# A change to a kernel

A Trainium2 kernel in raw Bass. Each change is traced through the code before it is run; then its result is given, and at the end why.

## The inputs

The reference program's inputs, by name, type and shape:

~~~text
x: float32 [8, 2048, 64]
adj: float32 [8, 2048, 2048]
nodemask: float32 [8, 2048]
L0_gnn_U: float32 [2048, 16]
L0_gnn_w_scale: float32 []
L1_gnn_W0: float32 [64, 128]
L1_gnn_b0: float32 [128]
L1_gnn_W1: float32 [128, 128]
L1_gnn_b1: float32 [128]
L1_gnn_W2: float32 [128, 128]
L1_gnn_b2: float32 [128]
L1_gnn_Wout: float32 [128, 64]
L1_gnn_bout: float32 [64]
L2_gnn_weight: float32 [64, 64]
L2_gnn_bias: float32 [64]
L3_gnn_weight: float32 [64, 64]
L3_gnn_bias: float32 [64]
L3_gnn_gamma: float32 [64]
L3_gnn_beta: float32 [64]
~~~

## The kernel

This version passes the check below. Parts that the changes do not touch are left out, as marked.

~~~python
import concourse.bass as bass
from concourse import mybir
from contextlib import ExitStack
F32 = mybir.dt.float32
F16 = mybir.dt.float16
BF16 = mybir.dt.bfloat16
ALU = mybir.AluOpType
ACT = mybir.ActivationFunctionType
AX = mybir.AxisListType
P = 128
B, N, C, H = 8, 2048, 64, 128
T = N // P
TP = T // 2
W = 512
HALF = T // 2
Q = N // W
TQ = W // P
R = 16
NC_ = T * C
LAYERS = 3
LN_EPS = 1e-5
DEG_EPS = 1e-12
BN_EPS = 1e-5
NORM_FLOOR = 1e-12
def build(nc, x_in, adj, mask_in, ut, wscale, w0, w1, w2, wout, l2w, l3w, b0, b1, b2, bout, l2b, l3b,
          gamma, beta, ident_in, fold_in, pick_in, out):
    ctx = ExitStack()
    with ctx:
        def sb(name, shape, dt=F32):
            return ctx.enter_context(nc.sbuf_tensor(name, shape, dt))
        def sem(name):
            return ctx.enter_context(nc.semaphore(name))
        def sems(name, n):
            return [sem(f"{name}{i}") for i in range(n)]
        y_all = nc.dram_tensor("y_all", (B, P, NC_), F32).ap()
        x3_all = nc.dram_tensor("x3_all", (B, P, NC_), F32).ap()
# ... lines 37 to 43 left out
        ht = sb("ht", [P, N])
# ... lines 45 to 66 left out
        deg = sb("deg", [P, 2, 2])
        half_neg = sb("half_neg", [P, HALF])
        d = sb("d", [P, T])
        wd = sb("wd", [P, T])
        mean = sb("mean", [P, T])
        rstd = sb("rstd", [P, 2, T])
        w0row = rows[:, 0, 0:H]
        tmp = rows[:, :, :].rearrange("p a w -> p (a w)")
        sq = gate[:, :, :].rearrange("p a w -> p (a w)")
        ysq = ht[:, 0:NC_]
        k_slot = pair[:, :, :, :].rearrange("p s h n -> p s (h n)").bitcast(F32)
        acc = ctx.enter_context(nc.psum_tensor("acc", [P, Q, W], F32))
        side = ctx.enter_context(nc.psum_tensor("side", [P, 2, 2, W], F32))
        turn, uu = side[:, :, 0, :], side[:, :, 1, :]
        consts_in = sem("consts_in")
        const_made = sem("const_made")
        b0_in = sem("b0_in")
        u_step = sem("u_step")
        col_in = sems("col_in", Q)
# ... lines 86 to 106 left out
        proj = sem("proj")
# ... lines 108 to 116 left out
        e_sum = sem("e_sum")
        res_step = sem("res_step")
        res_done = sem("res_done")
        cent_sum = sem("cent_sum")
        cent_mean = sem("cent_mean")
        cent_x = sem("cent_x")
        e_sq = sem("e_sq")
        e_var = sem("e_var")
        e_veps = sem("e_veps")
        e_rstd = sem("e_rstd")
        e_x = sem("e_x")
        x_hi = sem("x_hi")
        x_lo = sem("x_lo")
        y_bias = sem("y_bias")
        y_sq = sem("y_sq")
        y_var = sem("y_var")
        y_floor = sem("y_floor")
        y_rstd = sem("y_rstd")
        y_done = sem("y_done")
# ... lines 136 to 146 left out
        EPI = 3
        HC = HALF * C
        def half(ap, h):
            return ap[:, h * HC:(h + 1) * HC]
        def tiles(ap, h):
            return half(ap, h).rearrange("p (t c) -> p t c", c=C)
        def spread(ap, h):
            return ap[:, h * HALF:(h + 1) * HALF].unsqueeze(2).broadcast_to([P, HALF, C])
        def over_tiles(ap, n, w):
            return ap.unsqueeze(1).broadcast_to([P, n, w])
        def at_q(part_, i, q):
            return at[:, part_, bass.ds(i, 1), q * W:(q + 1) * W].rearrange("p a w -> p (a w)")
        def natural(e, h):
            bank = acc[:, h, :] if e == 3 else turn[:, h, :]
            return bank.rearrange("p (t c) -> p t c", c=C)
        def ring_block(s, q):
            return row_ring[:, q, :] if s == 0 else col_ring[:, q, :, :].rearrange("p t c -> p (t c)")
        PRODS = Q - 1 + Q
        N_CONSTS = 1 + P // R + 6 + 6 + 2 + 5 + 1 + 1
        W0_STEP = 14
        U_STEPS = W0_STEP + 3 * 4
        FINAL_MU = 1 + B + 3
        FINAL_HEAD = FINAL_MU + 3 * B + 3
        FINAL_STEPS = 10
        OPEN = 1
        OPEN_K = 2
        def start_at_one(eng, *opened):
            for s in opened:
                eng.sem_inc(s, OPEN)
        block = ctx.enter_context(nc.Block())
        @block.sync
        def _(sp):
            def blocks(b, i, col_free, row_free):
                for q in range(Q):
                    for free, count in col_free:
                        sp.wait_ge(free[q], count)
                    sp.dma_start(col_ring[:, q, :, :],
                                 adj[bass.ds(b, 1), q * W:(q + 1) * W, bass.ds(i * P, P)]
                                 .rearrange("a (t p) c -> p (a t) c", p=P)).then_inc(col_in[q], 16)
                    for free, count in row_free:
                        sp.wait_ge(free[q], count)
                    sp.dma_start(row_ring[:, q, :], row_block(b, i, q)).then_inc(row_in[q], 16)
            def row_block(b, i, q):
                return adj[bass.ds(b, 1), bass.ds(i * P, P), q * W:(q + 1) * W].rearrange("a p c -> p (a c)")
            with sp.Fori(0, B) as b:
                last = [(row_lo, b * T + OPEN)]
                blocks(b, 0, last, last)
                sp.wait_ge(x3_out, (b + 1) * 16)
                sp.wait_ge(x_lo, b * 6 + OPEN)
                sp.dma_start(x[:, :], x_in[bass.ds(b, 1), :, :].rearrange("a p n -> p (a n)")).then_inc(x_in_done, 16)
                with sp.Fori(1, T) as i:
                    blocks(b, i, [(turned, b * T + i + OPEN)], [(row_used, b * T + i + OPEN)])
                for s in range(2):
                    for q in range(Q):
                        sp.wait_ge((row_used if s == 0 else turned)[q], (b + 1) * T + OPEN)
                        sp.dma_start(ring_block(s, q), row_block(b, s, q)).then_inc((row_in if s == 0 else col_in)[q], 16)
                with sp.Fori(1, TP) as jj:
                    for s in range(2):
                        for q in range(Q):
                            sp.wait_ge(row_lo[q], b * T + jj * 2 + s - 1 + OPEN)
                            sp.dma_start(ring_block(s, q), row_block(b, jj * 2 + s, q))\
                              .then_inc((row_in if s == 0 else col_in)[q], 16)
            yf = at[:, 0, 0:8, :].rearrange("p a n -> p (a n)").bitcast(F32)
            xf = at[:, 0, 8:16, :].rearrange("p a n -> p (a n)").bitcast(F32)
            sp.wait_ge(y_out, 16 * (B + 1))
            sp.wait_ge(x3_out, 16 * (B + 1))
            sp.wait_ge(at_used, B * T + T)
            for b in range(B):
                sp.dma_start(yf[:, b * NC_:(b + 1) * NC_], y_all[b]).then_inc(fy_in[b], 16)
            for b in range(B):
                sp.dma_start(xf[:, b * NC_:(b + 1) * NC_], x3_all[b]).then_inc(fx_in[b], 16)
            for b in range(B):
                sp.wait_ge(f_dve, FINAL_HEAD + FINAL_STEPS * (b + 1))
                sp.dma_start(out[b], xf[:, b * NC_:(b + 1) * NC_]).then_inc(f_out, 16)
            sp.wait_ge(f_out, 16 * B)
        @block.tensor
        def _(pe):
            def unit(b, i, q):
                n = b * T + i
                pe.wait_ge(col_in[q], (b * (T + TP) + i + 1) * 16)
                before, more = (q + 2) % Q, int(q >= 2)
                pe.wait_ge(at_lo[before], n + more + OPEN)
                for t in range(TQ):
                    mm = nc.tensor.transpose(turn[:, q % 2, t * P:(t + 1) * P], col_ring[:, q, t, :], ident[:, :])
                mm.then_inc(turned[q], 1)
                pe.wait_ge(gated[before], n + more + OPEN)
                nc.tensor.matmul(uu[:, q % 2, :], ul[:, bass.ds(i * P, P)], ur[:, q * W:(q + 1) * W],
                                 start=True, stop=True).then_inc(uu_done[q], 1)
            def k_product(n, s, q, first=False, last=False):
                pe.wait_ge(v_done, n + 1)
                mm = nc.tensor.matmul(acc[0:C, q, :], v[:, s, :], k_slot[:, s, q * W:(q + 1) * W],
                                      start=first, stop=last)
                mm.then_inc(k_used[q], 1)
            def project(e, weights, c):
                k = C if e == 0 else P
                for t in range(c * TQ, (c + 1) * TQ):
                    mm = nc.tensor.matmul(natural(e, t // HALF)[:, t % HALF, :], ht[0:k, t * P:(t + 1) * P],
                                          weights, start=True, stop=True)
                if c % 2:
                    mm.then_inc(proj, 1)
            def project_all(e, b, weights):
                for c in range(Q):
                    pe.wait_ge(evac, (b * 4 + e) * Q + (Q if e == 3 else c + 1))
                    project(e, weights, c)
            def hidden(b, c):
                pe.wait_ge(evac, (b * 4 + 1) * Q + c + 1)
                nc.tensor.matmul(uu[:, c % 2, :], w0s[:, :], ht[:, c * W:(c + 1) * W], start=True, stop=True)\
                  .then_inc(hid_mm, 1)
            def messages(b, k, c):
# ... lines 256 to 263 left out
                mm.then_inc(msg_mm, 1)
            def agg_step(b, k, c, j, start=False, stop=False):
                s = k - 1
                hi = pair[:, s, 0, bass.ds(j * P, P)]
                lo = pair[:, s, 1, bass.ds(j * P, P)]
                nc.tensor.matmul(acc[:, c, :], hi, at_q(0, j, c), start=start, stop=False)
                nc.tensor.matmul(acc[:, c, :], hi, at_q(1, j, c), start=False, stop=False)
                return nc.tensor.matmul(acc[:, c, :], lo, at_q(0, j, c), start=False, stop=stop)
            def aggregate(b, k, c):
                agg_step(b, k, c, 0, start=True)
                with pe.Fori(1, T - 1, 2) as j:
                    agg_step(b, k, c, j)
                    agg_step(b, k, c, j + 1)
                agg_step(b, k, c, T - 1, stop=True).then_inc(agg, 1)
            def aggregate_tiles(b, k, c, g):
                for j in range(g * TQ, (g + 1) * TQ):
                    mm = agg_step(b, k, c, j, start=(j == 0), stop=(j == T - 1))
                if g == Q - 1:
                    mm.then_inc(agg, 1)
            def first_aggregates(b, k, between):
# ... lines 284 to 290 left out
                for g in range(2, Q):
                    pe.wait_ge(msg_lo, (b * 2 + k - 1) * Q + g + 1)
                    for c in range(2):
                        aggregate_tiles(b, k, c, g)
            def x_step(i, c, h, start=False, stop=False):
                xi = xs[:, bass.ds(i, 1), :].rearrange("p a c -> p (a c)")
                return nc.tensor.matmul(acc[:, c, :], xi, at_q(h, i, c), start=start, stop=stop)
            def x_steps(c, lo, hi):
# ... lines 299 to 305 left out
                if hi == T:
                    for k in range(2):
                        x_step(T - 1, c + k, 0)
                        x_step(T - 1, c + k, 1, stop=True).then_inc(agg, 1)
            def row_product(b, i, s, first=False, last=False):
                for q in range(Q):
                    pe.wait_ge(row_lo[q], b * T + i + 1 + OPEN)
# ... lines 313 to 318 left out
                mm.then_inc(slot_used[s], 1)
            def at_product(i, first=False):
                for q in range(Q):
                    x_step(i, q, 0, start=first)
                    mm = x_step(i, q, 1)
                mm.then_inc(at_used, 1)
            def at_products(lo, hi):
                with pe.Fori(lo, hi) as i:
                    at_product(i)
            def layer_3(b, more):
                pe.wait_ge(x_lo, b * 6 + 5 + OPEN)
                at_product(0, first=True)
                at_products(1, 4)
                if more:
                    for q in range(Q):
                        unit(b + 1, 0, q)
                at_products(4, 8)
                pe.wait_ge(x_lo, b * 6 + 6 + OPEN)
                at_product(8)
                if more:
                    for q in range(Q):
                        unit(b + 1, 1, q)
                at_products(9, T)
                for t in range(T):
                    mm = nc.tensor.matmul(acc[:, t // TQ, t % TQ * P:(t % TQ + 1) * P], xs[:, t, :], ident16[:, :],
                                          start=False, stop=(t % TQ == TQ - 1))
                    if t % TQ == TQ - 1:
                        mm.then_inc(prod, 1)
                project_all(3, b, l3ws[:, :])
                if more:
                    pe.wait_ge(y_bias, (b + 1) * 2 + OPEN)
            def two_stripes(b, jj, first):
                n = b * T + jj * 2
                for q, (s, before) in enumerate(((0, 2), (0, 2), (1, 1), (1, 1))):
                    unit(b, jj * 2, q)
                    k_product(n - before, s, (q + 2) % Q, first=(first and before == 2))
                for q, (s, before) in enumerate(((1, 2), (1, 2), (0, 1), (0, 1))):
                    unit(b, jj * 2 + 1, q)
                    k_product(n + 1 - before, s, (q + 2) % Q)
            def layers_0_to_2(b):
                n = b * T
                k_product(n, 0, 0, first=True)
                k_product(n, 0, 1, first=True)
                two_stripes(b, 1, True)
                with pe.Fori(2, TP) as jj:
                    two_stripes(b, jj, False)
                for q in (2, 3):
                    k_product(n + T - 2, 0, q)
                for q in range(Q):
                    k_product(n + T - 1, 1, q, last=True)
                pe.wait_ge(at_lo[3], (b + 1) * T + OPEN)
                project_all(0, b, fold[:, :])
                pe.wait_ge(x_lo, b * 6 + 1 + OPEN)
                pe.wait_ge(gated[3], (b + 1) * T + OPEN)
                x_steps(0, 0, HALF)
                pe.wait_ge(x_lo, b * 6 + 2 + OPEN)
                x_steps(0, HALF, T)
                x_steps(2, 0, HALF)
                hidden(b, 0)
                hidden(b, 1)
                x_steps(2, HALF, HALF + 3)
                messages(b, 1, 0)
                messages(b, 1, 1)
                x_steps(2, HALF + 3, T)
                first_aggregates(b, 1, [[lambda: hidden(b, 2), lambda: hidden(b, 3)],
                                        [lambda: messages(b, 1, 2), lambda: messages(b, 1, 3)]])
                aggregate(b, 1, 2)
                messages(b, 2, 0)
                messages(b, 2, 1)
                aggregate(b, 1, 3)
                messages(b, 2, 2)
                first_aggregates(b, 2, [[lambda: messages(b, 2, 3)], []])
                aggregate(b, 2, 2)
                pe.wait_ge(msg_f, (b + 1) * 2 * Q)
                for c in range(Q):
                    if c == 2:
                        aggregate(b, 2, 3)
                    pe.wait_ge(relu, (b * LAYERS + 2) * Q + c + 1)
                    project(1, wouts[:, :], c)
                pe.wait_ge(x_lo, b * 6 + 3 + OPEN)
                row_product(b, 0, 0, first=True)
                row_product(b, 1, 1)
                with pe.Fori(1, TP // 2) as jj:
                    row_product(b, jj * 2, 0)
                    row_product(b, jj * 2 + 1, 1)
                pe.wait_ge(x_lo, b * 6 + 4 + OPEN)
                row_product(b, HALF, 0)
                row_product(b, HALF + 1, 1)
                with pe.Fori(TP // 2 + 1, TP - 1) as jj:
                    row_product(b, jj * 2, 0)
                    row_product(b, jj * 2 + 1, 1)
                row_product(b, T - 2, 0)
                row_product(b, T - 1, 1, last=True)
                project_all(2, b, l2ws[:, :])
            start_at_one(pe, *turned, *slot_used)
            for used in k_used:
                pe.sem_inc(used, OPEN_K)
            pe.sem_inc(at_used, T)
            pe.wait_ge(u_step, W0_STEP - 1)
            pe.wait_ge(const_made, 1)
            for i in range(2):
                for q in range(Q):
                    unit(0, i, q)
            pe.wait_ge(b0_in, 32)
            pe.wait_ge(u_step, U_STEPS)
            with pe.Fori(0, B - 1) as b:
                layers_0_to_2(b)
                layer_3(b, True)
            layers_0_to_2(B - 1)
            layer_3(B - 1, False)
            yf = at[:, 0, 0:8, :].rearrange("p a n -> p (a n)").bitcast(F32)
            sqf = at[:, 1, 0:8, :].rearrange("p a n -> p (a n)").bitcast(F32)
            pe.wait_ge(f_dve, 1)
            pe.wait_ge(const_made, 2)
            nc.tensor.matmul(turn[:, 0, 0:1], all_ones[:, :], d[:, 0:1], start=True, stop=True).then_inc(f_pe, 1)
            for b in range(B):
                pe.wait_ge(f_dve, 2 + b)
# ... lines 436 to 448 left out
        def _(act):
            def head(b, i, q):
                n = b * T + i
                act.wait_ge(turned[q], n + 1 + OPEN)
                if q == 0:
                    act.wait_ge(at_used, n + 1)
                nc.scalar.activation(at_q(0, i, q), turn[:, q % 2, :], ACT.Copy).then_inc(at_hi[q], 1)
                act.wait_ge(uu_done[q], n + 1)
                act.wait_ge(k_done[(q + 2) % Q], n + int(q >= 2) + OPEN)
                nc.scalar.activation(gate[:, q % 2, :], uu[:, q % 2, :], ACT.Sigmoid).then_inc(gated[q], 1)
            def k_sum(n, s, q):
                act.wait_ge(k_done[q], n + 1 + OPEN)
                k = k_slot[:, s, q * W:(q + 1) * W]
                nc.scalar.activation(k, k, ACT.Copy, accum_out=part[:, s, q:q + 1]).then_inc(k_summed, 1)
            def pair_of_stripes(b, jj, last):
                for s in range(2):
                    i = jj * 2 + s
                    head(b, i, 1)
                    head(b, i, 2)
                    k_sum(b * T + i, s, 0)
                    head(b, i, 3)
                    if not (last and s == 1):
                        head(b, i + 1, 0)
                    k_sum(b * T + i, s, 2)
            def norm_steps(b, e):
                for h in range(2):
                    act.wait_ge(e_sum, b * 2 * EPI + 2 * e + h + 1)
                    nc.scalar.activation(half(sq, h), half(tmp, h), ACT.Square).then_inc(e_sq, 1)
            def x_high(b, e):
                keep = C - 1 if e == 0 else C
                for h in range(2):
                    act.wait_ge(e_x, b * 2 * EPI + 2 * e + h + 1)
                    nc.scalar.activation(xs[:, h * HALF:(h + 1) * HALF, 0:keep], tiles(x, h)[:, :, 0:keep], ACT.Copy)\
                      .then_inc(x_hi, 1)
            def evacuate(b, e, c):
                if e == 0:
                    act.wait_ge(k_used[c], (b + 1) * T + OPEN_K)
                elif e == 1:
                    act.wait_ge(agg, b * LAYERS * Q + c + 1)
                elif e == 2:
                    if c < Q - 1:
                        act.wait_ge(prod, b * PRODS + c + 1)
                    else:
                        act.wait_ge(slot_used[1], (b + 1) * TP + OPEN)
                else:
                    act.wait_ge(prod, b * PRODS + Q - 1 + c + 1)
                rows_ = slice(0, C if e == 0 else P)
                nc.scalar.activation(ht[rows_, c * W:(c + 1) * W], acc[rows_, c, :], ACT.Copy).then_inc(evac, 1)
            def rectify(b, k, c):
                if k == 0:
                    act.wait_ge(hid_mm, b * Q + c + 1)
                else:
                    act.wait_ge(agg, (b * LAYERS + k) * Q + c + 1)
                nc.scalar.activation(ht[:, c * W:(c + 1) * W], uu[:, c % 2, :] if k == 0 else acc[:, c, :],
                                     ACT.Relu).then_inc(relu, 1)
            def message_high(b, k, c):
                act.wait_ge(msg_f, (b * 2 + k - 1) * Q + c + 1)
                nc.scalar.activation(pair[:, k - 1, 0, c * W:(c + 1) * W], rows[:, c % 2, :], ACT.Copy).then_inc(msg_hi, 1)
            def row_high(b, jj, s, q):
                act.wait_ge((row_in if s == 0 else col_in)[q], (b * (T + TP) + T + jj + 1) * 16)
                if q == 0:
                    act.wait_ge(agg, (b * LAYERS + 2 + s) * Q)
                    act.wait_ge(slot_used[s], b * TP + jj + OPEN)
                nc.scalar.activation(pair[:, s, 0, q * W:(q + 1) * W], ring_block(s, q), ACT.Copy).then_inc(row_hi[q], 1)
            def layers_0_to_2(b):
                head(b, 2, 0)
                with act.Fori(1, TP - 1) as jj:
                    pair_of_stripes(b, jj, False)
                pair_of_stripes(b, TP - 1, True)
                for c in range(Q):
                    evacuate(b, 0, c)
                norm_steps(b, 0)
                x_high(b, 0)
                for c in range(0, Q, 2):
                    evacuate(b, 1, c)
                    evacuate(b, 1, c + 1)
                    rectify(b, 0, c)
                    rectify(b, 0, c + 1)
                    message_high(b, 1, c)
                    message_high(b, 1, c + 1)
                rectify(b, 1, 0)
                rectify(b, 1, 1)
                rectify(b, 1, 2)
                message_high(b, 2, 0)
                message_high(b, 2, 1)
                rectify(b, 1, 3)
                message_high(b, 2, 2)
                message_high(b, 2, 3)
                for q in range(Q):
                    row_high(b, 0, 0, q)
                for c in range(Q):
                    rectify(b, 2, c)
                norm_steps(b, 1)
                x_high(b, 1)
                for q in range(Q):
                    row_high(b, 0, 1, q)
                with act.Fori(1, TP) as jj:
                    for s in range(2):
                        for q in range(Q):
                            row_high(b, jj, s, q)
                for c in range(Q):
                    evacuate(b, 2, c)
                norm_steps(b, 2)
                x_high(b, 2)
                act.dma_start(x3_all[bass.ds(b, 1), :, :].rearrange("a p n -> p (a n)"), x[:, :]).then_inc(x3_out, 16)
            def layer_3(b, more):
                if more:
                    head(b + 1, 0, 0)
                    pair_of_stripes(b + 1, 0, True)
                for c in range(Q):
                    evacuate(b, 3, c)
                act.wait_ge(proj, (b + 1) * 8)
                for h in range(2):
                    act.wait_ge(y_bias, b * 2 + h + 1 + OPEN)
                    nc.scalar.activation(half(ysq, h), half(y, h), ACT.Square).then_inc(y_sq, 1)
                act.wait_ge(y_done, b * 2 + 2)
                act.dma_start(y_all[bass.ds(b, 1), :, :].rearrange("a p n -> p (a n)"), y[:, :]).then_inc(y_out, 16)
            start_at_one(act, *gated)
            act.sem_inc(x3_out, 16)
            act.sem_inc(y_out, 16)
            act.dma_start(pick[:, :], pick_in).then_inc(consts_in, 16)
            for g in range(P // R):
                act.dma_start(ht[g * R:(g + 1) * R, :], ut).then_inc(consts_in, 16)
            for dst, src in ((ident, ident_in), (fold, fold_in), (w1s, w1), (w2s, w2), (wouts, wout), (mask, mask_in)):
                act.dma_start(dst[:, :], src).then_inc(consts_in, 16)
# ... lines 574 to 579 left out
            for n, v in enumerate((bout, l2b, l3b, gamma, beta)):
                act.dma_start(cbias[:, n, :], v.partition_broadcast(P)).then_inc(consts_in, 16)
            act.dma_start(wsc[:, :], wscale.partition_broadcast(P)).then_inc(consts_in, 16)
            act.dma_start(w0row, w0[C - 1, :].partition_broadcast(P)).then_inc(consts_in, 16)
            act.wait_ge(consts_in, N_CONSTS * 16)
            nc.scalar.activation(ident16[:, :], ident[:, :], ACT.Copy).then_inc(const_made, 1)
            head(0, 0, 0)
            pair_of_stripes(0, 0, True)
            act.wait_ge(u_step, W0_STEP)
            for h in range(2):
                act.dma_start(w0s[(h + 1) * C - 1:(h + 1) * C, :], b0.rearrange("(a h) -> a h", a=1)).then_inc(b0_in, 16)
            with act.Fori(0, B - 1) as b:
                layers_0_to_2(b)
                layer_3(b, True)
            layers_0_to_2(B - 1)
            layer_3(B - 1, False)
            xf = at[:, 0, 8:16, :].rearrange("p a n -> p (a n)").bitcast(F32)
            sqf = at[:, 1, 0:8, :].rearrange("p a n -> p (a n)").bitcast(F32)
            with act.Fori(0, B) as b:
                act.wait_ge(f_dve, FINAL_HEAD + FINAL_STEPS * b + 7)
                nc.scalar.activation(sqf[:, bass.ds(b * NC_, NC_)], xf[:, bass.ds(b * NC_, NC_)], ACT.Square)\
                  .then_inc(f_act, 1)
        @block.vector
        def _(dve):
            def unit(b, jj, s, q):
                i = jj * 2 + s
                n = b * T + i
                dve.wait_ge(row_in[q], (b * (T + TP) + i + 1) * 16)
                dve.wait_ge(at_hi[q], n + 1)
                if q == 0:
                    dve.wait_ge(slot_used[s], b * TP + OPEN)
                dve.wait_ge(k_used[q], n - 1 + OPEN_K)
                k = k_slot[:, s, q * W:(q + 1) * W]
                nc.vector.tensor_tensor(k, row_ring[:, q, :], turn[:, q % 2, :], ALU.add).then_inc(row_used[q], 1)
                nc.vector.tensor_tensor(at_q(1, i, q), turn[:, q % 2, :], at_q(0, i, q), ALU.subtract)\
                  .then_inc(at_lo[q], 1)
                if q % 2:
                    dve.wait_ge(row_used[q], n + 1 + OPEN)
                    dve.wait_ge(gated[q], n + 1 + OPEN)
                    nc.vector.scalar_tensor_tensor(k, k, 1.0, gate[:, 1, :], ALU.mult, ALU.mult,
                                                   accum_out=part[:, s, q:q + 1]).then_inc(k_done[q], 1)
            def degree(n, s):
                for q in (1, 3):
                    dve.wait_ge(k_done[q], n + 1 + OPEN)
                dve.wait_ge(k_summed, (n + 1) * 2)
                nc.vector.tensor_reduce(deg[:, s, 0:1], part[:, s, :], AX.X, ALU.add).then_inc(deg_sum, 1)
                dve.wait_ge(deg_sum, n + 1)
                nc.vector.tensor_scalar(deg[:, s, 1:2], deg[:, s, 0:1], 0.5, DEG_EPS, ALU.mult, ALU.max)\
                  .then_inc(deg_done, 1)
            def centre_x(b):
                dve.wait_ge(x_in_done, (b + 1) * 16)
                nc.vector.tensor_reduce(mean[:, :], x[:, :].rearrange("p (t c) -> p t c", c=C), AX.X, ALU.add)\
                  .then_inc(cent_sum, 1)
                dve.wait_ge(cent_sum, b + 1)
                nc.vector.tensor_scalar(mean[:, :], mean[:, :], -1.0 / C, None, ALU.mult).then_inc(cent_mean, 1)
                dve.wait_ge(cent_mean, b + 1)
                for h in range(2):
                    ins = nc.vector.tensor_tensor(tiles(res, h), tiles(x, h), spread(mean, h), ALU.add)
                ins.then_inc(cent_x, 1)
            def norm(b, e):
                nth = b * 2 * EPI + 2 * e + 1
                for h in range(2):
                    dve.wait_ge(proj, b * 8 + 2 * e + h + 1)
                    if e == 0:
                        nc.vector.tensor_tensor(tiles(tmp, h), natural(e, h), spread(wd, h), ALU.mult).then_inc(e_scaled, 1)
                    elif e == 1:
                        m = mask[:, bass.ds(b * T + h * HALF, HALF)].unsqueeze(2).broadcast_to([P, HALF, C])
                        nc.vector.tensor_tensor(tiles(tmp, h), natural(e, h), m, ALU.mult).then_inc(e_scaled, 1)
                    if e < 2:
                        dve.wait_ge(e_scaled, b * 4 + 2 * e + h + 1)
                    if e == 0:
                        dve.wait_ge(cent_x, b + 1)
                    elif h == 0:
                        dve.wait_ge(res_done, b * 2 + e)
                    nc.vector.tensor_tensor(half(tmp, h), half(tmp, h) if e < 2 else turn[:, h, :], half(res, h),
                                            ALU.add).then_inc(e_sum, 1)
                for h in range(2):
                    r = rstd[:, 0, h * HALF:(h + 1) * HALF]
                    dve.wait_ge(e_sq, nth + h)
                    nc.vector.tensor_reduce(r, tiles(sq, h), AX.X, ALU.add).then_inc(e_var, 1)
                    dve.wait_ge(e_var, nth + h)
                    nc.vector.tensor_scalar(r, r, 1.0 / C, LN_EPS, ALU.mult, ALU.add).then_inc(e_veps, 1)
                for h in range(2):
                    dve.wait_ge(e_rstd, nth + h)
                    nc.vector.tensor_tensor(tiles(x, h), tiles(tmp, h), spread(rstd[:, 1, :], h), ALU.mult).then_inc(e_x, 1)
            def x_low(b, e):
                keep = C - 1 if e == 0 else C
                for h in range(2):
                    dve.wait_ge(x_hi, b * 6 + 2 * e + h + 1)
                    s = slice(h * HALF, (h + 1) * HALF)
                    if e == 0:
                        nc.vector.memset(xs[:, s, C - 1:C], 1.0)
                        nc.vector.memset(xs[:, s, P - 1:P], 0.0)
                    nc.vector.tensor_tensor(xs[:, s, C:C + keep], tiles(x, h)[:, :, 0:keep], xs[:, s, 0:keep],
                                            ALU.subtract).then_inc(x_lo, 1)
            def message(b, k, c):
                n = (b * 2 + k - 1) * Q + c
                dve.wait_ge(msg_mm, n + 1)
                nc.vector.tensor_tensor(rows[:, c % 2, :].rearrange("p (t h) -> p t h", h=H),
                                        turn[:, c % 2, :].rearrange("p (t h) -> p t h", h=H),
                                        over_tiles(bias[:, k - 1, :], TQ, H), ALU.add).then_inc(msg_f, 1)
                dve.wait_ge(msg_f, n + 1)
                dve.wait_ge(msg_hi, n + 1)
                cols = slice(c * W, (c + 1) * W)
                nc.vector.tensor_tensor(pair[:, k - 1, 1, cols], rows[:, c % 2, :], pair[:, k - 1, 0, cols],
                                        ALU.subtract).then_inc(msg_lo, 1)
            def row_low(b, i, s, q):
                dve.wait_ge(row_hi[q], b * T + i + 1)
                cols = slice(q * W, (q + 1) * W)
                nc.vector.tensor_tensor(pair[:, s, 1, cols], ring_block(s, q), pair[:, s, 0, cols], ALU.subtract)\
                  .then_inc(row_lo[q], 1)
            def stripe(b, jj, s):
                for q in range(Q):
                    unit(b, jj, s, q)
                degree(b * T + jj * 2 + s, s)
            def layers_0_to_2(b):
                with dve.Fori(1, TP) as jj:
                    for s in range(2):
                        stripe(b, jj, s)
                dve.wait_ge(v_done, (b + 1) * T)
                nc.vector.tensor_scalar(wd[:, :], d[:, :], wsc[:, :], 0.5, ALU.mult, ALU.mult).then_inc(wd_done, 1)
                dve.wait_ge(wd_done, b + 1)
                norm(b, 0)
                x_low(b, 0)
                for k in range(1, LAYERS):
                    for c in range(Q):
                        message(b, k, c)
                for q in range(Q):
                    row_low(b, 0, 0, q)
                norm(b, 1)
                x_low(b, 1)
                for q in range(Q):
                    row_low(b, 1, 1, q)
                with dve.Fori(1, TP) as jj:
                    for s in range(2):
                        for q in range(Q):
                            row_low(b, jj * 2 + s, s, q)
                norm(b, 2)
                x_low(b, 2)
            def layer_3(b, more):
                if more:
                    centre_x(b + 1)
                    for s in range(2):
                        stripe(b + 1, 0, s)
                for h in range(2):
                    dve.wait_ge(proj, b * 8 + 6 + h + 1)
                    if h == 0:
                        dve.wait_ge(y_out, (b + 1) * 16)
                    nc.vector.tensor_tensor(tiles(y, h), natural(3, h), over_tiles(cbias[:, 2, :], HALF, C),
                                            ALU.add).then_inc(y_bias, 1)
                for h in range(2):
                    r = rstd[:, 0, h * HALF:(h + 1) * HALF]
                    dve.wait_ge(y_sq, b * 2 + h + 1)
                    nc.vector.tensor_reduce(r, tiles(ysq, h), AX.X, ALU.add).then_inc(y_var, 1)
                    dve.wait_ge(y_var, b * 2 + h + 1)
                    nc.vector.tensor_scalar(r, r, NORM_FLOOR ** 2, None, ALU.max).then_inc(y_floor, 1)
                for h in range(2):
                    dve.wait_ge(y_rstd, b * 2 + h + 1)
                    nc.vector.tensor_tensor(tiles(y, h), tiles(y, h), spread(rstd[:, 1, :], h), ALU.mult)\
                      .then_inc(y_done, 1)
            start_at_one(dve, *row_used, *row_lo, *at_lo, k_done[1], k_done[3], x_lo, y_bias)
            u = [0]
            def u_next(ins):
                u[0] += 1
                ins.then_inc(u_step, 1)
                dve.wait_ge(u_step, u[0])
            u_next(nc.vector.memset(ones[:, :], 1.0))
            u_next(nc.vector.memset(half_neg[:, :], -0.5))
            dve.wait_ge(consts_in, N_CONSTS * 16)
            u1 = pair[:, 0, 0, :].bitcast(BF16)
            u_next(nc.vector.tensor_copy(u1, ht[:, :]))
            for lr, dst in ((0, ul), (1, ur)):
                u_next(nc.vector.tensor_scalar(dst[:, :], u1, pick[:, 3 * lr:3 * lr + 1], None, ALU.mult))
            for n in (1, 2):
                u_next(nc.vector.tensor_tensor(ht[:, :], ht[:, :], u1, ALU.subtract))
                u_next(nc.vector.tensor_copy(u1, ht[:, :]))
                for lr, dst in ((0, ul), (1, ur)):
                    u_next(nc.vector.scalar_tensor_tensor(dst[:, :], u1, pick[:, 3 * lr + n:3 * lr + n + 1],
                                                          dst[:, :], ALU.mult, ALU.add))
            u_next(nc.vector.tensor_tensor(w0s[:, :], w0s[:, :], w0row, ALU.subtract))
            for w in (wouts[:, :], l2ws[:, :], cbias[:, 0, :], cbias[:, 1, :]):
                u_next(nc.vector.tensor_reduce(csum[:, 0:1], w, AX.X, ALU.add))
                u_next(nc.vector.tensor_scalar(csum[:, 1:2], csum[:, 0:1], -1.0 / C, None, ALU.mult))
                u_next(nc.vector.tensor_scalar(w, w, csum[:, 1:2], None, ALU.add))
            assert u[0] == U_STEPS
            centre_x(0)
            for s in range(2):
                stripe(0, 0, s)
            with dve.Fori(0, B - 1) as b:
                layers_0_to_2(b)
                layer_3(b, True)
            layers_0_to_2(B - 1)
            layer_3(B - 1, False)
            yf = at[:, 0, 0:8, :].rearrange("p a n -> p (a n)").bitcast(F32)
            xf = at[:, 0, 8:16, :].rearrange("p a n -> p (a n)").bitcast(F32)
            sqf = at[:, 1, 0:8, :].rearrange("p a n -> p (a n)").bitcast(F32)
            step = [0]
            def link(ins, wait=True):
                step[0] += 1
                ins.then_inc(f_dve, 1)
                if wait:
                    dve.wait_ge(f_dve, step[0])
            def graph(ap, b):
                return ap[:, bass.ds(b * NC_, NC_)]
            def graph_tiles(ap, b):
                return graph(ap, b).rearrange("p (t c) -> p t c", c=C)
            def graph_mask(b):
                return mask[:, bass.ds(b * T, T)].unsqueeze(2).broadcast_to([P, T, C])
# ... lines 788 to 808 left out
            for b in range(B):
# ... lines 810 to 819 left out
                dve.wait_ge(f_act, b + 1)
                link(nc.vector.tensor_reduce(r, graph_tiles(sqf, b), AX.X, ALU.add))
                link(nc.vector.tensor_scalar(r, r, 1.0 / C, LN_EPS, ALU.mult, ALU.add))
                dve.wait_ge(f_pool, b + 2)
                link(nc.vector.tensor_tensor(graph_tiles(xf, b), graph_tiles(xf, b),
                                             rstd[:, 1, :].unsqueeze(2).broadcast_to([P, T, C]), ALU.mult))
        @block.gpsimd
        def _(pool):
            def k_even(n, s, q):
                pool.wait_ge(row_used[q], n + 1 + OPEN)
                pool.wait_ge(gated[q], n + 1 + OPEN)
                k = k_slot[:, s, q * W:(q + 1) * W]
                nc.gpsimd.tensor_tensor(k, k, gate[:, 0, :], ALU.mult).then_inc(k_done[q], 1)
            start_at_one(pool, k_done[0], k_done[2])
            pool.wait_ge(u_step, 2)
            def stripe(b, jj, s):
                n = b * T + jj * 2 + s
                k_even(n, s, 0)
                k_even(n, s, 2)
                di = d[:, bass.ds(jj * 2 + s, 1)]
                pool.wait_ge(deg_done, n + 1)
                nc.gpsimd.tensor_tensor(di, deg[:, s, 1:2], half_neg[:, 0:1], ALU.pow).then_inc(d_done, 1)
                pool.wait_ge(d_done, n + 1)
                pool.wait_ge(x_in_done, (b + 1) * 16)
                pool.wait_ge(k_used[3], n - 1 + OPEN_K)
                nc.gpsimd.tensor_tensor(v[:, s, :], x[:, bass.ds((jj * 2 + s) * C, C)],
                                        di.broadcast_to([P, C]), ALU.mult).then_inc(v_done, 1)
            def deviation(b, e):
                for h in range(2):
                    r = slice(h * HALF, (h + 1) * HALF)
                    pool.wait_ge(e_veps, b * 2 * EPI + 2 * e + h + 1)
                    nc.gpsimd.tensor_tensor(rstd[:, 1, r], rstd[:, 0, r], half_neg[:, :], ALU.pow).then_inc(e_rstd, 1)
            def residual(b, e):
                pool.wait_ge(e_x, b * 2 * EPI + 2 * e)
                all_tiles = res[:, :].rearrange("p (t c) -> p t c", c=C)
                bias_e = over_tiles(cbias[:, e - 1, :], T, C)
                if e == 1:
                    m = mask[:, bass.ds(b * T, T)].unsqueeze(2).broadcast_to([P, T, C])
                    nc.gpsimd.tensor_tensor(all_tiles, bias_e, m, ALU.mult).then_inc(res_step, 1)
                    pool.wait_ge(res_step, b + 1)
                    nc.gpsimd.tensor_tensor(res[:, :], res[:, :], x[:, :], ALU.add).then_inc(res_done, 1)
                else:
                    nc.gpsimd.tensor_tensor(all_tiles, x[:, :].rearrange("p (t c) -> p t c", c=C), bias_e,
                                            ALU.add).then_inc(res_done, 1)
            def layers_0_to_2(b):
                with pool.Fori(1, TP) as jj:
                    for s in range(2):
                        stripe(b, jj, s)
                deviation(b, 0)
                residual(b, 1)
                deviation(b, 1)
                residual(b, 2)
                deviation(b, 2)
            def layer_3(b, more):
                if more:
                    for s in range(2):
                        stripe(b + 1, 0, s)
                for h in range(2):
                    r = slice(h * HALF, (h + 1) * HALF)
                    pool.wait_ge(y_floor, b * 2 + h + 1)
                    nc.gpsimd.tensor_tensor(rstd[:, 1, r], rstd[:, 0, r], half_neg[:, :], ALU.pow).then_inc(y_rstd, 1)
            for s in range(2):
                stripe(0, 0, s)
            with pool.Fori(0, B - 1) as b:
                layers_0_to_2(b)
                layer_3(b, True)
            layers_0_to_2(B - 1)
            layer_3(B - 1, False)
            pool.wait_ge(f_dve, FINAL_HEAD - 1)
            nc.gpsimd.tensor_tensor(ht[:, 3 * C:4 * C], ht[:, 2 * C:3 * C], half_neg[:, 0:1].broadcast_to([P, C]), ALU.pow).then_inc(f_pool, 1)
            with pool.Fori(0, B) as b:
                pool.wait_ge(f_dve, FINAL_HEAD + FINAL_STEPS * b + 9)
                nc.gpsimd.tensor_tensor(rstd[:, 1, :], rstd[:, 0, :], half_neg[:, 0:1].broadcast_to([P, T]), ALU.pow).then_inc(f_pool, 1)
def kernel(x, adj, nodemask, L0_gnn_U, L0_gnn_w_scale, L1_gnn_W0, L1_gnn_b0, L1_gnn_W1, L1_gnn_b1, L1_gnn_W2,
           L1_gnn_b2, L1_gnn_Wout, L1_gnn_bout, L2_gnn_weight, L2_gnn_bias, L3_gnn_weight, L3_gnn_bias,
# ... lines 895 to 905 left out
    def a(v):
        return np.ascontiguousarray(np.asarray(v))
# ... lines 908 to 920 left out
    args = {n: nc.dram_tensor(n, v.shape, mybir.dt.from_np(v.dtype), kind="ExternalInput").ap()
            for n, v in arrays.items()}
    out = nc.dram_tensor("out", (B, P, NC_), F32, kind="ExternalOutput").ap()
# ... lines 924 to 928 left out
~~~

## The check

Each version is built for the chip and then run in the instruction-level simulator with its race detector on. The run must end, and the outputs must be finite and agree with the reference within bounds. A version can fail by a data race, a semaphore race, a deadlock, NaN or inf, wrong values, a read of memory that it has not written, or a refusal by the build. The simulator fills memory that was never written with NaN and refuses most reads of bytes that still belong to an earlier tile.

## Change 1, to the kernel above

~~~diff
--- before.py
+++ after.py
@@ -73,7 +73,6 @@
         w0row = rows[:, 0, 0:H]
         tmp = rows[:, :, :].rearrange("p a w -> p (a w)")
         sq = gate[:, :, :].rearrange("p a w -> p (a w)")
-        ysq = ht[:, 0:NC_]
         k_slot = pair[:, :, :, :].rearrange("p s h n -> p s (h n)").bitcast(F32)
         acc = ctx.enter_context(nc.psum_tensor("acc", [P, Q, W], F32))
         side = ctx.enter_context(nc.psum_tensor("side", [P, 2, 2, W], F32))
@@ -123,6 +122,7 @@
         e_sq = sem("e_sq")
         e_var = sem("e_var")
         e_veps = sem("e_veps")
+        e_inverse = sem("e_inverse")
         e_rstd = sem("e_rstd")
         e_x = sem("e_x")
         x_hi = sem("x_hi")
@@ -346,22 +346,24 @@
                         mm.then_inc(prod, 1)
                 project_all(3, b, l3ws[:, :])
                 if more:
-                    pe.wait_ge(y_bias, (b + 1) * 2 + OPEN)
-            def two_stripes(b, jj, first):
+                    two_stripes(b + 1, 1, first=True)
+            def two_stripes(b, jj, first=False, wait_y=True):
                 n = b * T + jj * 2
                 for q, (s, before) in enumerate(((0, 2), (0, 2), (1, 1), (1, 1))):
                     unit(b, jj * 2, q)
+                    if first and q == 0:
+                        if wait_y:
+                            pe.wait_ge(y_bias, b * 2 + OPEN)
+                        k_product(n - 2, 0, 0, first=True)
+                        k_product(n - 2, 0, 1, first=True)
                     k_product(n - before, s, (q + 2) % Q, first=(first and before == 2))
                 for q, (s, before) in enumerate(((1, 2), (1, 2), (0, 1), (0, 1))):
                     unit(b, jj * 2 + 1, q)
                     k_product(n + 1 - before, s, (q + 2) % Q)
             def layers_0_to_2(b):
                 n = b * T
-                k_product(n, 0, 0, first=True)
-                k_product(n, 0, 1, first=True)
-                two_stripes(b, 1, True)
                 with pe.Fori(2, TP) as jj:
-                    two_stripes(b, jj, False)
+                    two_stripes(b, jj)
                 for q in (2, 3):
                     k_product(n + T - 2, 0, q)
                 for q in range(Q):
@@ -419,6 +421,7 @@
             for i in range(2):
                 for q in range(Q):
                     unit(0, i, q)
+            two_stripes(0, 1, first=True, wait_y=False)
             pe.wait_ge(b0_in, 32)
             pe.wait_ge(u_step, U_STEPS)
             with pe.Fori(0, B - 1) as b:
@@ -474,6 +477,10 @@
                 for h in range(2):
                     act.wait_ge(e_sum, b * 2 * EPI + 2 * e + h + 1)
                     nc.scalar.activation(half(sq, h), half(tmp, h), ACT.Square).then_inc(e_sq, 1)
+                for h in range(2):
+                    r = slice(h * HALF, (h + 1) * HALF)
+                    act.wait_ge(e_inverse, b * 2 * EPI + 2 * e + h + 1)
+                    nc.scalar.activation(rstd[:, 1, r], rstd[:, 0, r], ACT.Sqrt).then_inc(e_rstd, 1)
             def x_high(b, e):
                 keep = C - 1 if e == 0 else C
                 for h in range(2):
@@ -511,8 +518,7 @@
                     act.wait_ge(slot_used[s], b * TP + jj + OPEN)
                 nc.scalar.activation(pair[:, s, 0, q * W:(q + 1) * W], ring_block(s, q), ACT.Copy).then_inc(row_hi[q], 1)
             def layers_0_to_2(b):
-                head(b, 2, 0)
-                with act.Fori(1, TP - 1) as jj:
+                with act.Fori(2, TP - 1) as jj:
                     pair_of_stripes(b, jj, False)
                 pair_of_stripes(b, TP - 1, True)
                 for c in range(Q):
@@ -557,10 +563,13 @@
                     pair_of_stripes(b + 1, 0, True)
                 for c in range(Q):
                     evacuate(b, 3, c)
-                act.wait_ge(proj, (b + 1) * 8)
+                if more:
+                    head(b + 1, 2, 0)
                 for h in range(2):
                     act.wait_ge(y_bias, b * 2 + h + 1 + OPEN)
-                    nc.scalar.activation(half(ysq, h), half(y, h), ACT.Square).then_inc(y_sq, 1)
+                    nc.scalar.activation(half(tmp, h), half(y, h), ACT.Square).then_inc(y_sq, 1)
+                if more:
+                    pair_of_stripes(b + 1, 1, False)
                 act.wait_ge(y_done, b * 2 + 2)
                 act.dma_start(y_all[bass.ds(b, 1), :, :].rearrange("a p n -> p (a n)"), y[:, :]).then_inc(y_out, 16)
             start_at_one(act, *gated)
@@ -586,6 +595,8 @@
             head(0, 0, 0)
             pair_of_stripes(0, 0, True)
             act.wait_ge(u_step, W0_STEP)
+            head(0, 2, 0)
+            pair_of_stripes(0, 1, False)
             for h in range(2):
                 act.dma_start(w0s[(h + 1) * C - 1:(h + 1) * C, :], b0.rearrange("(a h) -> a h", a=1)).then_inc(b0_in, 16)
             with act.Fori(0, B - 1) as b:
@@ -601,12 +612,12 @@
                   .then_inc(f_act, 1)
         @block.vector
         def _(dve):
-            def unit(b, jj, s, q):
+            def unit(b, jj, s, q, first=False):
                 i = jj * 2 + s
                 n = b * T + i
                 dve.wait_ge(row_in[q], (b * (T + TP) + i + 1) * 16)
                 dve.wait_ge(at_hi[q], n + 1)
-                if q == 0:
+                if first and q == 0:
                     dve.wait_ge(slot_used[s], b * TP + OPEN)
                 dve.wait_ge(k_used[q], n - 1 + OPEN_K)
                 k = k_slot[:, s, q * W:(q + 1) * W]
@@ -659,6 +670,8 @@
                     nc.vector.tensor_reduce(r, tiles(sq, h), AX.X, ALU.add).then_inc(e_var, 1)
                     dve.wait_ge(e_var, nth + h)
                     nc.vector.tensor_scalar(r, r, 1.0 / C, LN_EPS, ALU.mult, ALU.add).then_inc(e_veps, 1)
+                    dve.wait_ge(e_veps, nth + h)
+                    nc.vector.reciprocal(r, r).then_inc(e_inverse, 1)
                 for h in range(2):
                     dve.wait_ge(e_rstd, nth + h)
                     nc.vector.tensor_tensor(tiles(x, h), tiles(tmp, h), spread(rstd[:, 1, :], h), ALU.mult).then_inc(e_x, 1)
@@ -688,14 +701,17 @@
                 cols = slice(q * W, (q + 1) * W)
                 nc.vector.tensor_tensor(pair[:, s, 1, cols], ring_block(s, q), pair[:, s, 0, cols], ALU.subtract)\
                   .then_inc(row_lo[q], 1)
-            def stripe(b, jj, s):
-                for q in range(Q):
+            def stripe(b, jj, s, first=False, start=False):
+                unit(b, jj, s, 0, first=first)
+                if not start:
+                    degree(b * T + jj * 2 + s - 1, 1 - s)
+                for q in range(1, Q):
                     unit(b, jj, s, q)
-                degree(b * T + jj * 2 + s, s)
             def layers_0_to_2(b):
-                with dve.Fori(1, TP) as jj:
+                with dve.Fori(2, TP) as jj:
                     for s in range(2):
                         stripe(b, jj, s)
+                degree((b + 1) * T - 1, 1)
                 dve.wait_ge(v_done, (b + 1) * T)
                 nc.vector.tensor_scalar(wd[:, :], d[:, :], wsc[:, :], 0.5, ALU.mult, ALU.mult).then_inc(wd_done, 1)
                 dve.wait_ge(wd_done, b + 1)
@@ -720,19 +736,23 @@
                 if more:
                     centre_x(b + 1)
                     for s in range(2):
-                        stripe(b + 1, 0, s)
+                        stripe(b + 1, 0, s, first=True, start=(s == 0))
                 for h in range(2):
                     dve.wait_ge(proj, b * 8 + 6 + h + 1)
                     if h == 0:
                         dve.wait_ge(y_out, (b + 1) * 16)
                     nc.vector.tensor_tensor(tiles(y, h), natural(3, h), over_tiles(cbias[:, 2, :], HALF, C),
                                             ALU.add).then_inc(y_bias, 1)
+                if more:
+                    stripe(b + 1, 1, 0)
                 for h in range(2):
                     r = rstd[:, 0, h * HALF:(h + 1) * HALF]
                     dve.wait_ge(y_sq, b * 2 + h + 1)
-                    nc.vector.tensor_reduce(r, tiles(ysq, h), AX.X, ALU.add).then_inc(y_var, 1)
+                    nc.vector.tensor_reduce(r, tiles(tmp, h), AX.X, ALU.add).then_inc(y_var, 1)
                     dve.wait_ge(y_var, b * 2 + h + 1)
                     nc.vector.tensor_scalar(r, r, NORM_FLOOR ** 2, None, ALU.max).then_inc(y_floor, 1)
+                if more:
+                    stripe(b + 1, 1, 1)
                 for h in range(2):
                     dve.wait_ge(y_rstd, b * 2 + h + 1)
                     nc.vector.tensor_tensor(tiles(y, h), tiles(y, h), spread(rstd[:, 1, :], h), ALU.mult)\
@@ -763,8 +783,9 @@
                 u_next(nc.vector.tensor_scalar(w, w, csum[:, 1:2], None, ALU.add))
             assert u[0] == U_STEPS
             centre_x(0)
-            for s in range(2):
-                stripe(0, 0, s)
+            for jj in range(2):
+                for s in range(2):
+                    stripe(0, jj, s, first=(jj == 0), start=(jj + s == 0))
             with dve.Fori(0, B - 1) as b:
                 layers_0_to_2(b)
                 layer_3(b, True)
@@ -832,10 +853,8 @@
                 nc.gpsimd.tensor_tensor(k, k, gate[:, 0, :], ALU.mult).then_inc(k_done[q], 1)
             start_at_one(pool, k_done[0], k_done[2])
             pool.wait_ge(u_step, 2)
-            def stripe(b, jj, s):
+            def scaled(b, jj, s):
                 n = b * T + jj * 2 + s
-                k_even(n, s, 0)
-                k_even(n, s, 2)
                 di = d[:, bass.ds(jj * 2 + s, 1)]
                 pool.wait_ge(deg_done, n + 1)
                 nc.gpsimd.tensor_tensor(di, deg[:, s, 1:2], half_neg[:, 0:1], ALU.pow).then_inc(d_done, 1)
@@ -844,11 +863,12 @@
                 pool.wait_ge(k_used[3], n - 1 + OPEN_K)
                 nc.gpsimd.tensor_tensor(v[:, s, :], x[:, bass.ds((jj * 2 + s) * C, C)],
                                         di.broadcast_to([P, C]), ALU.mult).then_inc(v_done, 1)
-            def deviation(b, e):
-                for h in range(2):
-                    r = slice(h * HALF, (h + 1) * HALF)
-                    pool.wait_ge(e_veps, b * 2 * EPI + 2 * e + h + 1)
-                    nc.gpsimd.tensor_tensor(rstd[:, 1, r], rstd[:, 0, r], half_neg[:, :], ALU.pow).then_inc(e_rstd, 1)
+            def stripe(b, jj, s, start=False):
+                n = b * T + jj * 2 + s
+                k_even(n, s, 0)
+                if not start:
+                    scaled(b, jj - 1 + s, 1 - s)
+                k_even(n, s, 2)
             def residual(b, e):
                 pool.wait_ge(e_x, b * 2 * EPI + 2 * e)
                 all_tiles = res[:, :].rearrange("p (t c) -> p t c", c=C)
@@ -862,24 +882,26 @@
                     nc.gpsimd.tensor_tensor(all_tiles, x[:, :].rearrange("p (t c) -> p t c", c=C), bias_e,
                                             ALU.add).then_inc(res_done, 1)
             def layers_0_to_2(b):
-                with pool.Fori(1, TP) as jj:
+                with pool.Fori(2, TP) as jj:
                     for s in range(2):
                         stripe(b, jj, s)
-                deviation(b, 0)
+                scaled(b, TP - 1, 1)
                 residual(b, 1)
-                deviation(b, 1)
                 residual(b, 2)
-                deviation(b, 2)
             def layer_3(b, more):
                 if more:
                     for s in range(2):
-                        stripe(b + 1, 0, s)
+                        stripe(b + 1, 0, s, start=(s == 0))
+                    stripe(b + 1, 1, 0)
                 for h in range(2):
                     r = slice(h * HALF, (h + 1) * HALF)
                     pool.wait_ge(y_floor, b * 2 + h + 1)
                     nc.gpsimd.tensor_tensor(rstd[:, 1, r], rstd[:, 0, r], half_neg[:, :], ALU.pow).then_inc(y_rstd, 1)
-            for s in range(2):
-                stripe(0, 0, s)
+                if more:
+                    stripe(b + 1, 1, 1)
+            for jj in range(2):
+                for s in range(2):
+                    stripe(0, jj, s, start=(jj + s == 0))
             with pool.Fori(0, B - 1) as b:
                 layers_0_to_2(b)
                 layer_3(b, True)
~~~

### Trace

1. Hunks in order.
 - Names: `ysq` (a view of `ht`) goes; semaphore `e_inverse` is added.
 - PE `layer_3`: the tail wait on `y_bias` becomes `two_stripes(b + 1, 1, first=True)`. `two_stripes` now contains the two opening `k_product` calls. `layers_0_to_2` starts at `jj` = 2.
 - PE prologue: `two_stripes(0, 1, first=True, wait_y=False)` stands before `pe.wait_ge(b0_in, 32)`.
 - ACT `norm_steps`: Sqrt from `rstd[:,0]` to `rstd[:,1]`, inc `e_rstd`.
 - ACT `layers_0_to_2`: `head(b,2,0)` goes, the loop runs from 2. `layer_3`: `head(b+1,2,0)`, squares into `tmp`, then `pair_of_stripes(b+1,1,False)`; the `proj` wait goes.
 - ACT prologue: `head(0,2,0)` and `pair_of_stripes(0,1,False)` before the two `b0_in` DMAs.
 - DVE: `slot_used` wait only with `first`; `reciprocal`; `degree` one stripe late; stripes 2 and 3 moved into `layer_3` and the prologue.
 - Pool: `deviation` goes; `scaled` one stripe late; stripes 2 and 3 moved likewise.

2. New normalisation. DVE does `dve.wait_ge(e_veps, nth + h)`, then `reciprocal(r, r)` in SBUF, inc `e_inverse`. ACT waits `e_inverse` at `b*6 + 2e + h + 1`, the same numbering as `nth + h`. The square root of the reciprocal equals the old power -0.5. Could ACT overwrite `rstd[:,1]` while DVE reads it? For e > 0, `x_high` on ACT has waited both `e_x`; across batches ACT has waited `y_done, b * 2 + 2`. Could DVE rewrite `rstd[:,0]` under the Sqrt? DVE waits `e_rstd` before `e_x`, and later reductions come after that. Closed.

3. Squares of y now in `tmp`, i.e. `rows`. The last earlier readers of `tmp` are DVE's `e_x` multiplies, waited by `x_high`. The new reader is DVE's reduce after `y_sq`; DVE waits `y_var` before going on, and the next DVE writer is `norm(b+1,0)`. The removed `proj` wait guarded `ht`, which the squares no longer touch. Closed.

4. Delayed degree. Can `part[:, s, :]` for stripe n be overwritten by n+2 before its reduction? `k_sum(n+2, s, 0)` waits `k_done[0]`, which needs `row_used[0]` from unit(n+2, q0), issued after stripe n+1, which holds `degree(n)` with its `deg_sum` wait. Can `deg[:, s, 1]` be overwritten before Pool's power reads it? `degree(n)` needs `k_summed` at 2(n+1), hence `k_even(n, s, 2)`, which Pool issues after `scaled(n-1)`, itself after `scaled(n-2)` and its waited `d_done`. Closed.

5. Pool indices. `scaled(b, jj - 1 + s, 1 - s)`: (0,1) gives stripe 0, (1,0) gives stripe 1, (1,1) gives 2; the tail `scaled(b, TP - 1, 1)` gives 15. All 16 are covered once. The `v` slot is guarded by `k_used[3] >= n + 1`, which means products through n-2 are done.

6. PE order of products. The first call gives product 0 on q0, q1, q2, q3, then product 1 on q0 to q3, then product 2 on q0 and q1. The per-quarter counts match the old order. In `layer_3` the first `k_product` write to acc bank 0 comes after `y_bias >= (b+1)*2 + 1`, which is opening 1 plus 2(b+1) increments, so both `natural(3, h)` reads are finished. Banks 2 and 3 were evacuated before `project_all(3)`. Closed.

7. Does the `slot_used` wait cover enough with `first` only? It runs for stripes 0 and 1 at `b*TP + 1`; `slot_used` never falls, so stripe 2 needs no repeat. Stripe 2 also waits `k_used` for product 0. Closed.

8. Steady `layer_3`, with local stripe numbers. ACT: `head(2,0)`, `y_sq`, then `pair_of_stripes(b+1, 1, False)`. With `last` False, the line `if not (last and s == 1): head(b, i + 1, 0)` at i = 3 issues head(4,0). It needs the transpose of unit(4,0), which PE issues first in its next `layers_0_to_2`. Between `two_stripes(b+1,1)` and that loop PE has no wait on anything ACT does afterwards; `at_lo[2]` for stripe 3 comes from DVE's `stripe(b+1,1,1)`, placed before the `y_rstd` waits. Pool gives `y_rstd` after stripe 2, whose gates come from ACT after `y_sq`. No cycle here.

9. The same head(4,0) in the prologue. ACT order is: `act.wait_ge(u_step, W0_STEP)`, `head(0, 2, 0)`, `pair_of_stripes(0, 1, False)`, then the two `act.dma_start(w0s[...])...then_inc(b0_in, 16)`. Inside the pair, s = 1, i = 3, `last` = False, so `head(0, 4, 0)` runs. It does `act.wait_ge(turned[q], n + 1 + OPEN)` with n = 4, so `turned[0] >= 6`.

10. How far can `turned[0]` get? PE opens it with 1. `unit(0, 0, 0)` and `unit(0, 1, 0)` bring it to 3. `two_stripes(0, 1, ...)` runs stripes 2 and 3, bringing it to 5. The next PE instruction is `pe.wait_ge(b0_in, 32)`. `unit(0, 4, 0)`, the sixth count, is the first thing in `layers_0_to_2(0)` at jj = 2, behind that wait.

11. Could `b0_in` reach 32 otherwise? Its printed increments are two DMAs of 16, both on ACT and both after the pair. 2 × 16 = 32 is exactly the waited value. Lines 574 to 579 are left out; they precede the table-bias loads, and no printed line suggests they feed `b0_in`, since b0 is written into `w0s` only after `u_step` reaches `W0_STEP`. So ACT waits on PE's sixth transpose and PE waits on ACT's DMAs.

12. Does the old code have this cycle? There the ACT prologue used `pair_of_stripes(0, 0, True)`, whose `last` suppresses the next head, and the DMAs followed at once. The cycle is new. It does not depend on timing: each engine's stream is in order, and DVE, Pool and SP increment neither `turned` nor `b0_in`.

13. Does ACT really get as far as that head? Stripes 0 to 3 need DVE past its setup: `u_step` continues to `U_STEPS` without ACT or PE, then `centre_x(0)` needs `x_in`, which SP loads after block 0. Products 0 to 2 find their `v_done`. Even if something stopped earlier, the result would still be a stall.

14. Forecast. The data moves in steps 2 to 8 close. The certain fault is the prologue cycle of steps 9 to 11, met in batch 0 on every schedule: ACT stuck at `turned[0] >= 6` with the value 5, PE stuck at `b0_in >= 32` with the value 0. The version should hang.

Verdict before the run: it deadlocks (chance of passing: 3 in 100).

### Result

The version deadlocked.

~~~text
DeadlockException: Deadlock detected!
simulate(): machine quiescent with 5 timeline(s) still parked — deadlock:
  Core 0: PE waits for ACT, ACT waits for PE.
  The program has branches, so an instruction said to be still to come may never run.
  Core 0: PE is stuck at I-490 (EventSemaphore, just after kernel.py:237): b0_in (Sem102) is 0 and must be >= 32. ACT I-3893 (DMACopy, kernel.py:601) would add 16, but comes 5 instructions after I-3886, where ACT is stuck; 1 more instruction would add to it.
  Core 0: ACT is stuck at I-3886 (EventSemaphore, just before kernel.py:458): turned0 (Sem113) is 5 and must be >= 6. PE I-522 (Matmult, kernel.py:230) would add 1, but comes 11 instructions after I-490, where PE is stuck; 7 more instructions would add to it.
  Core 0: DVE is stuck at I-5099 (EventSemaphore, just before kernel.py:624): at_hi0 (Sem121) is 4 and must be >= 5. ACT I-3887 (Activation, kernel.py:458) would add 1, but comes 1 instruction after I-3886, where ACT is stuck; 11 more instructions would add to it.
  Core 0: SP is stuck at I-6765 (FusedRegOps, just before kernel.py:183): turned0 (Sem113) is 5 and must be >= 6. PE I-522 (Matmult, kernel.py:230) would add 1, but comes 11 instructions after I-490, where PE is stuck; 7 more instructions would add to it.
  Core 0: PL is stuck at I-6478 (EventSemaphore, just before kernel.py:853): row_used0 (Sem129) is 5 and must be >= 6. DVE I-5100 (TensorTensor, kernel.py:624) would add 1, but comes 1 instruction after I-5099, where DVE is stuck; 7 more instructions would add to it.
~~~

## Trying a fix

Steps 9 to 11 found it: PE I-490 holds at `b0_in` 0 of 32, ACT I-3886 at `turned0` 5 of 6. ACT must issue both `b0` transfers before `head(0, 4, 0)`; placing them directly after the `W0_STEP` wait keeps the moved stripes.

~~~diff
--- before.py
+++ after.py
@@ -596,8 +596,8 @@
             pair_of_stripes(0, 0, True)
             act.wait_ge(u_step, W0_STEP)
+            for h in range(2):
+                act.dma_start(w0s[(h + 1) * C - 1:(h + 1) * C, :], b0.rearrange("(a h) -> a h", a=1)).then_inc(b0_in, 16)
             head(0, 2, 0)
             pair_of_stripes(0, 1, False)
-            for h in range(2):
-                act.dma_start(w0s[(h + 1) * C - 1:(h + 1) * C, :], b0.rearrange("(a h) -> a h", a=1)).then_inc(b0_in, 16)
             with act.Fori(0, B - 1) as b:
                 layers_0_to_2(b)
~~~

The transfers still follow the wait for the last update of `w0s`, so they bring no new overlap, and `b0_in` can reach 32 without PE's sixth transpose. PE then enters its loop and feeds `head(0, 4, 0)`. What remains is a fault that the hang hid, above all in the steady `layer_3` or in the delayed `degree` and `scaled`; recounting their waits shows no cycle, so a pass is likely. Chance of passing: 87 in 100.

The patched version passed the check.

The run confirms that the reordered prologue ends and passes; the patched version was not run on a chip. The patch cures the cycle, adds no wait and keeps every moved stripe. Two wordings need correcting. "PE's sixth transpose": six is the count, and one is OPEN, so the fifth unit on quarter 0 is meant. "ACT must issue both": PE's `b0_in` wait could instead move later, to before `hidden`, the first printed use of `w0s` on PE; that was not run.

## Why change 1 failed

The deciding rule comes from the code: a wait cannot be met by an increment that stands behind another wait depending on it. Before the change, `pair_of_stripes(0, 0, True)` suppressed the look-ahead head, so ACT reached the `w0s` DMAs first. A chip would hang too, since the Trainium skill's page "Debugging Trainium Hangs" lists an unsatisfiable set of semaphore waits as a cause. That is not run.

The trace in hindsight. Steps 9 to 11 decided it. Step 11 miscounts once: "PE's sixth transpose". The wait is for the sixth count, but one count is OPEN, so it is the fifth unit's transpose group on quarter 0, that of stripe 4; step 10 has the count right. Step 8 says of stripe 2 "whose gates come from ACT after `y_sq`"; the gate of quarter 0 comes from `head(b + 1, 2, 0)`, before the squares. Its no-cycle finding survives. Step 11 also leaned on left-out lines for other `b0_in` increments; the printed value 0 settles that none arrived. The patched version runs the moves of steps 2 to 8 unchanged.

To carry over. When pipelined work is hoisted, into a prologue or elsewhere, follow each wait in it, such as that of a look-ahead call, to the increment it waits for, and check that the other engine reaches that increment without needing anything the waiting engine issues later.
